# A change to a kernel

A Trainium2 kernel in raw Bass. Each change is traced through the code before it is run; then its result is given, and at the end why.

## The inputs

The reference program's inputs, by name, type and shape:

~~~text
x: float32 [50000, 256]
src: int32 [50000]
dst: int32 [50000]
edge_type_2: int32 [50000]
L0_gnn_W_rel: float32 [2, 256, 256]
L0_gnn_b_rel: float32 [2, 256]
L0_gnn_W_ih: float32 [1024, 256]
L0_gnn_b_ih: float32 [1024]
L0_gnn_b_hh: float32 [1024]
L0_gnn_W1: float32 [128, 256]
L0_gnn_b1: float32 [128]
L0_gnn_W2: float32 [128, 128]
L0_gnn_b2: float32 [128]
L0_gnn_W3: float32 [256, 128]
L0_gnn_b3: float32 [256]
~~~

## The kernel

This version passes the check below. Parts that the changes do not touch are left out, as marked.

~~~python
import concourse.bass as bass
from concourse import mybir
from contextlib import ExitStack
F32 = mybir.dt.float32
F16 = mybir.dt.float16
I32 = mybir.dt.int32
ALU = mybir.AluOpType
ACT = mybir.ActivationFunctionType
P = 128
D = 256
KH = D // P
NODES = 50000
# ... lines 13 to 15 left out
BLOCKS = 4
ROWS = 125
COLS = EDGES // BLOCKS // ROWS
PAIR = 2 * P
BLOCK_PAIRS = (ROWS * COLS + 2 * (PAIR - 1)) // PAIR
BLOCK_TILES = 2 * BLOCK_PAIRS
BLOCK_SLOTS = BLOCK_PAIRS * PAIR
PAIRS = BLOCKS * BLOCK_PAIRS
TILES = 2 * PAIRS
# ... lines 25 to 27 left out
PARTS = 3
SRC_LOW, DST_LOW = 5, 10
DST_HIGH = NODES.bit_length() - DST_LOW
# ... lines 31 to 36 stand in the diff
AGG_PART = AGG_ROWS // P * D
# ... lines 38 to 44 stand in the diff
CHUNKS = 6
WEIGHT_LOADS = 14
CHUNK_ROWS = [0, 512, 768, 128, 640, 896]
# ... lines 48 to 59 stand in the diff
    def slot(self, ring):
        assert self.unroll % ring == 0
        return self.u % ring
    def turn(self, ring):
        return self.j * (self.unroll // ring) + self.u // ring
# ... lines 65 to 70 stand in the diff
    def within(self, count):
        return not isinstance(self.j, int) or 0 <= self.n < count
# ... lines 73 to 86 stand in the diff
        ctx.enter_context(nc.allow_non_contiguous_dma(reason="bias columns, once"))
        def sb(name, shape, dt=F32):
            return ctx.enter_context(nc.sbuf_tensor(name, shape, dt))
        def sem(name):
            return ctx.enter_context(nc.semaphore(name))
        bank = [ctx.enter_context(nc.psum_tensor(f"bank{i}", [P, 512], F32)) for i in range(8)]
        agg = nc.dram_tensor("agg", (AGG_ROWS, D), F32).ap()
        dst_rows = nc.dram_tensor("dst_rows", (TILES, P), F32).ap()
        iotaf = sb("iotaf", [P, P])
        part_id = sb("part_id", [P, 1])
        ident = sb("ident", [P, P])
        ones = sb("ones", [P, P])
        ones16 = sb("ones16", [P, PAIR], F16)
        earlier = sb("earlier", [P, SAME_BLOCKS, P], F16)
# ... lines 101 to 103 left out
        src_slot = sb("src_slot", [P, TILES], I32)
        dst_slot = sb("dst_slot", [P, TILES])
        pair_rel = sb("pair_rel", [1, PAIRS], I32)
        REL_W = KH * 2 * D
        relT = sb("relT", [P, NUM_REL * REL_W], F16)
        relT_v = relT[:, :].rearrange("p (r k s o) -> p r k s o", r=NUM_REL, k=KH, s=2)
        ihT = sb("ihT", [P, KH, 2, CHUNKS * P], F16)
        w1T = sb("w1T", [P, 2, KH * RH], F16)
        w2T = sb("w2T", [P, 2, RH], F16)
        w3T = sb("w3T", [P, 2, D], F16)
        brel_parts = sb("brel_parts", [P, NUM_REL * D], F16)
# ... lines 115 to 129 left out
        s_hi = sb("s_hi", [P, 2, KH * PAIR], F16)
        s_lo = sb("s_lo", [P, 2, KH * PAIR], F16)
        h_hi = sb("h_hi", [P, 2, KH * PAIR], F16)
        h_lo = sb("h_lo", [P, 2, KH * PAIR], F16)
        m_hi = sb("m_hi", [P, 4, 2 * D], F16)
        m_lo = sb("m_lo", [P, 4, 2 * D], F16)
        same = sb("same", [P, 2, SAME_BLOCKS, P], F16)
        same_before = sb("same_before", [P, 2, SAME_BLOCKS, P], F16)
        count_tmp = sb("count_tmp", [P, 2, SAME_BLOCKS, P], F16)
        before = sb("before", [P, 4, 2])
# ... lines 140 to 143 left out
        def tmp(name, shape, dt=F32):
            return prep_ctx.enter_context(nc.sbuf_tensor(name, shape, dt))
        upper = tmp("upper", [P, P])
        zeros = tmp("zeros", [P, ZERO_W])
        edge_i = tmp("edge_i", [ROWS, 3, BLOCKS, COLS], I32)
        rel_f = tmp("rel_f", [ROWS, BLOCKS, COLS])
        is_rel = tmp("is_rel", [ROWS, 2, BLOCKS, COLS])
        cum = tmp("cum", [ROWS, 2, BLOCKS, COLS])
        row_total = tmp("row_total", [ROWS, 2 * BLOCKS])
        prefix = tmp("prefix", [P, 4 * BLOCKS])
        slot_a = tmp("slot_a", [ROWS, BLOCKS, COLS])
        slot_b = tmp("slot_b", [ROWS, BLOCKS, COLS])
        slot_i = tmp("slot_i", [ROWS, BLOCKS, COLS], I32)
        tile_i = tmp("tile_i", [ROWS, BLOCKS, COLS], I32)
        tile16 = tmp("tile16", [ROWS, BLOCKS * COLS], F16)
        lane16 = tmp("lane16", [ROWS, BLOCKS * COLS], F16)
        parts_i = tmp("parts_i", [ROWS, PARTS, BLOCKS * COLS], I32)
        mixed_i = tmp("mixed_i", [ROWS, 2, BLOCKS * COLS], I32)
        dst_1 = tmp("dst_1", [ROWS, BLOCKS * COLS], I32)
# ... lines 163 to 171 stand in the diff
        dst_plus = tmp("dst_plus", [P, BLOCKS * BLOCK_TILES])
        dst_mark = tmp("dst_mark", [P, BLOCKS * BLOCK_TILES])
        dst_row_sb = tmp("dst_row_sb", [BLOCK_TILES, BLOCKS, P])
        rel_nat = tmp("rel_nat", [P, NUM_REL, KH, D])
        ih_nat = tmp("ih_nat", [P, CHUNKS, D])
        w1_nat = tmp("w1_nat", [P, D])
        w2_nat = tmp("w2_nat", [P, RH])
        w3_nat = tmp("w3_nat", [P, KH, RH])
        brel_row = tmp("brel_row", [2, NUM_REL * D])
        brel_hi = tmp("brel_hi", [2, NUM_REL * D], F16)
        prep_ctx.close()
        agg_in = sb("agg_in", [P, 2, UT, D])
        a_hi = sb("a_hi", [P, 2, KH, UNIT], F16)
        a_lo = sb("a_lo", [P, 2, KH, UNIT], F16)
# ... lines 186 to 191 left out
        hn_hi = sb("hn_hi", [P, 2, KH, UNIT], F16)
        hn_lo = sb("hn_lo", [P, 2, KH, UNIT], F16)
        x1 = sb("x1", [P, UNIT])
        x1_hi = sb("x1_hi", [P, UNIT], F16)
        x1_lo = sb("x1_lo", [P, UNIT], F16)
        x2 = sb("x2", [P, UNIT])
        x2_hi = sb("x2_hi", [P, UNIT], F16)
        x2_lo = sb("x2_lo", [P, UNIT], F16)
        y = sb("y", [P, 2, UT, D])
        edges_in = sem("edges_in")
# ... lines 202 to 208 stand in the diff
        prefix_read = sem("prefix_read")
        hot_is_ready = sem("hot_is_ready")
        iota_ready = sem("iota_ready")
        hot_ready = sem("hot_ready")
        hot_last_ready = sem("hot_last_ready")
        hot_used = sem("hot_used")
        block_placed = sem("block_placed")
        block_out = sem("block_out")
        pair_rel_ready = sem("pair_rel_ready")
        src_slots_ready = sem("src_slots_ready")
        dst_slots_ready = sem("dst_slots_ready")
# ... lines 220 to 225 stand in the diff
        w_lo = sem("w_lo")
        bias_ready = sem("bias_ready")
        src_loaded = [sem(f"src_loaded{i}") for i in range(8)]
# ... lines 229 to 240 left out
        s_hi_ready = sem("s_hi_ready")
        s_ready = sem("s_ready")
# ... lines 243 to 278 left out
        def weight_groups():
# ... lines 280 to 284 left out
            for k in range(KH):
                for part in range(2):
                    cs = range(part * CHUNKS // 2, (part + 1) * CHUNKS // 2)
                    cols = slice(part * half, (part + 1) * half)
# ... lines 289 to 294 left out
            return groups
        GROUPS = weight_groups()
        W_BANK = [bank[4 + g % 4] for g in range(len(GROUPS))]
# ... lines 298 to 309 stand in the diff
            return t[bass.ds(unit_rows(u), UNIT), :].rearrange("(p t) d -> p t d", t=UT)
        block = ctx.enter_context(nc.Block())
        @block.sync
        def _(sp):
            for i, t in enumerate((src, dst, rel)):
                sp.dma_start(edge_i[:, i, :, :], t.rearrange("(b p c) -> p b c", b=BLOCKS, c=COLS)).then_inc(edges_in, 16)
            for r in range(NUM_REL):
                sp.dma_start(rel_nat[:, r, :, :], w_rel[r, :, :].rearrange("(c p) i -> p c i", p=P)).then_inc(weights_in, 16)
            for c in range(CHUNKS // KH):
                row = CHUNK_ROWS[c]
                sp.dma_start(ih_nat[:, c::CHUNKS // KH, :],
                             w_ih[row:row + D, :].rearrange("(h p) i -> p h i", p=P)).then_inc(weights_in, 16)
            sp.dma_start(w1_nat[:, :], w1).then_inc(weights_in, 16)
            sp.dma_start(w2_nat[:, :], w2).then_inc(weights_in, 16)
            sp.dma_start(w3_nat[:, :, :], w3.rearrange("(c p) i -> p c i", p=P)).then_inc(weights_in, 16)
            sp.wait_ge(zero_tile, 1)
            sp.wait_ge(edges_in, 48)
# ... lines 327 to 347 stand in the diff
                    wait_from(sp, same_ready, (g.n - 1) * 2)
# ... lines 349 to 354 stand in the diff
                k = at + 2
                if k.within(UNITS):
                    wait_from(sp, a_turned, k.n - 1)
                    sp.dma_start(agg_in[:, k.slot(2), :, :], unit_view(agg, k.n)).then_inc(agg_loaded[k.slot(2)], 16)
                k = at - 3
                if k.within(UNITS):
                    sp.wait_ge(x_added[k.slot(2)], 16 * (k.turn(2) + 1))
                    if isinstance(k.n, int) and k.n == UNITS - 1:
                        sp.wait_ge(stored[(k - 1).slot(2)], 16 * ((k - 1).turn(2) + 1))
                    sp.dma_start(unit_view(out, k.n), y[:, k.slot(2), :, :]).then_inc(stored[k.slot(2)], 16)
            run_steps(sp, -2, last=UNITS + 3, step=node_step, **NODE_RUN)
            for s in range(2):
                sp.wait_ge(stored[s], 16 * len(range(s, UNITS, 2)))
        @block.gpsimd
        def _(pool):
# ... lines 370 to 380 left out
            def step(at):
                if not at.odd:
                    return
                k = at - 4
                if k.within(PAIRS):
# ... lines 386 to 392 stand in the diff
                    for t in range(QUAD):
                        e = k - 1 + t // 2
                        nc.gpsimd.indirect_dma_start(
                            out=agg[:, :],
                            out_offset=bass.IndirectOffsetOnAxis(ap=scatter_idx[:, e.slot(8), t % 2:t % 2 + 1], axis=0),
                            in_=summed[:, g.slot(4), t, :], in_offset=None, compute_op=ALU.add).then_inc(scattered, 16)
                for k in (at + 7, at + 8):
                    if k.within(PAIRS):
                        pool.wait_ge(src_loaded[k.slot(8)], 16 * (k.turn(8) + 1))
                        wait_from(pool, normed, k.n - 7)
                        pool.sem_inc(gathers_cleared, 1)
                        for t in range(2):
                            nc.gpsimd.indirect_dma_start(
                                out=xg[:, k.slot(8), t, :], out_offset=None, in_=x[:, :],
                                in_offset=bass.IndirectOffsetOnAxis(ap=src_ring[:, k.slot(8), t:t + 1], axis=0)
                            ).then_inc(gathered[k.slot(8)], 16)
            run_steps(pool, -8, last=PAIRS + 5, step=step, **EDGE_RUN)
            def node_step(at):
                k = at - 2
                if k.within(UNITS):
                    pool.wait_ge(y_ready, k.n + 1)
                    nc.gpsimd.dma_start(out=y[:, k.slot(2), :, :], in_=unit_view(x, k.n),
                                        accum_op=ALU.add).then_inc(x_added[k.slot(2)], 16)
            run_steps(pool, 2, last=UNITS + 2, step=node_step, **NODE_RUN)
        @block.scalar
        def _(act):
# ... lines 419 to 425 left out
            nc.scalar.copy(iota16[:, :, :], iotaf[0:ROWS, :].unsqueeze(2).to_broadcast([ROWS, P, BATCH])).then_inc(iota_ready, 1)
            for g, (_, targets) in enumerate(GROUPS):
                act.wait_ge(w_turned, g + 1)
                for lo, hi, to_hi, _, k in targets:
                    last = nc.scalar.copy(to_hi, part_view(W_BANK[g], lo, hi, k))
# ... lines 431 to 450 stand in the diff
                    g = k.quad
                    act.wait_ge(sum_done, g.n + 1)
                    wait_from(act, scattered, (g.n - 3) * 16 * QUAD)
                    for half in range(2):
                        nc.scalar.copy(summed[:, g.slot(4), half * 2:half * 2 + 2, :].rearrange("p t d -> p (t d)"),
                                       B_G[half][:, :]).then_inc(summed_ready, 1)
# ... lines 457 to 463 stand in the diff
                    for t in range(2):
                        blocks = same_span(2 * k.odd + t)
                        last = nc.scalar.activation(count_tmp[:, k.quad.slot(2), blocks, :],
                                                    same_before[:, k.quad.slot(2), blocks, :], ACT.Copy,
                                                    accum_out=before[:, k.slot(4), t:t + 1])
                    last.then_inc(before_ready, 1)
                k = at + 2
                if k.within(PAIRS):
                    act.wait_ge(var_ready, k.n + 1)
                    nc.scalar.activation(std[:, k.slot(2), :], mean_var[:, k.slot(4), :, 1], ACT.Sqrt,
                                         bias=eps[:, 0:1]).then_inc(std_ready, 1)
                k = at - 1
                if k.within(PAIRS):
                    act.wait_ge(h_done, k.n + 1)
                    nc.scalar.activation(h_hi[:, k.slot(2), :], B_H[k.slot(2)][:, :], ACT.Relu).then_inc(h_hi_ready, 1)
                k = at + 1
                if k.within(PAIRS):
                    act.wait_ge(shift_ready, k.n + 1)
                    for t in range(2):
# ... lines 483 to 488 stand in the diff
                    nc.scalar.activation(m_hi[:, k.slot(4), :], B_M[k.slot(2)][:, :], ACT.Relu).then_inc(m_hi_ready, 1)
            run_steps(act, -2, last=PAIRS + 5, step=step, **EDGE_RUN)
            def gate(k, c):
# ... lines 492 to 500 left out
            def node_step(at):
                if at.within(UNITS):
# ... lines 503 to 506 left out
                if k.within(UNITS):
                    act.wait_ge(x1_done, k.n + 1)
                    nc.scalar.activation(x1[:, :], N_X[:, :], ACT.Relu, bias=b1_col[:, 0:1]).then_inc(x1_f_ready, 1)
                if at.within(UNITS):
                    gate(at, 3)
                k = at + 1
                if k.within(UNITS):
# ... lines 514 to 516 left out
                if at.within(UNITS):
                    gate(at, 4)
                k = at - 1
                if k.within(UNITS):
                    act.wait_ge(x2_done, k.n + 1)
                    nc.scalar.activation(x2[:, :], N_X[:, :], ACT.Relu, bias=b2_col[:, 0:1]).then_inc(x2_f_ready, 1)
# ... lines 523 to 527 left out
        def _(dve):
            done = [0]
            def chained(ins):
                done[0] += 1
                ins.then_inc(prep, 1)
                dve.wait_ge(prep, done[0])
            nc.vector.memset(zeros[:, :], 0.0).then_inc(zero_tile, 1)
# ... lines 535 to 562 left out
            nc.vector.tensor_copy(prefix[:, :], bank[0][:, 0:4 * BLOCKS]).then_inc(prefix_read, 1)
            dve.wait_ge(prefix_read, 1)
            nc.vector.tensor_tensor(pair_rel[:, :].rearrange("p (b q) -> p b q", b=BLOCKS), pair_start[:, :, :],
                                    prefix[0:1, 2 * BLOCKS:3 * BLOCKS].unsqueeze(2).to_broadcast([1, BLOCKS, BLOCK_PAIRS]),
                                    ALU.is_ge).then_inc(pair_rel_ready, 1)
            for b in range(BLOCKS):
                nc.vector.tensor_scalar(slot_a[:, b, :], cum[:, 0, b, :], prefix[0:ROWS, b:b + 1],
                                        -1.0 - BLOCK_SLOTS, ALU.add, ALU.add)
                last = nc.vector.tensor_scalar(slot_b[:, b, :], cum[:, 1, b, :], prefix[0:ROWS, BLOCKS + b:BLOCKS + b + 1],
                                               -1.0, ALU.add, ALU.mult)
            chained(last)
            nc.vector.tensor_tensor(slot_a[:, :, :], slot_a[:, :, :], is_rel[:, 0, :, :], ALU.mult)
            chained(nc.vector.tensor_tensor(slot_b[:, :, :], slot_b[:, :, :], is_rel[:, 1, :, :], ALU.mult))
            chained(nc.vector.scalar_tensor_tensor(out=slot_i[:, :, :].rearrange("p b c -> p (b c)"),
                                                   in0=slot_a[:, :, :].rearrange("p b c -> p (b c)"),
                                                   scalar=float(BLOCK_SLOTS),
                                                   in1=slot_b[:, :, :].rearrange("p b c -> p (b c)"),
                                                   op0=ALU.add, op1=ALU.add))
            chained(nc.vector.tensor_scalar(tile_i[:, :, :], slot_i[:, :, :], 7, None, ALU.arith_shift_right))
            chained(nc.vector.tensor_copy(tile16[:, :], tile_i[:, :, :].rearrange("p b c -> p (b c)")))
            chained(nc.vector.tensor_scalar(tile_i[:, :, :], slot_i[:, :, :], P - 1, None, ALU.bitwise_and))
            nc.vector.tensor_copy(parts16[:, :, :], parts_i[:, 0:PARTS - 1, :])
            nc.vector.tensor_copy(last_part[:, :], parts_i[:, PARTS - 1, :])
            chained(nc.vector.tensor_copy(lane16[:, :], tile_i[:, :, :].rearrange("p b c -> p (b c)")))
            for g, (_, targets) in enumerate(GROUPS):
                dve.wait_ge(w_hi, g + 1)
                for lo, hi, to_hi, to_lo, k in targets:
                    last = nc.vector.tensor_tensor(to_lo, part_view(W_BANK[g], lo, hi, k), to_hi, ALU.subtract)
                last.then_inc(w_lo, 1)
            dve.wait_ge(weights_in, 16 * WEIGHT_LOADS)
            nc.vector.tensor_tensor(gate_b[:, :], bih_col[:, :], bhh_col[:, :], ALU.add)
            chained(nc.vector.tensor_copy(brel_hi[:, :], brel_row[:, :]))
            chained(nc.vector.tensor_tensor(brel_parts[0:2, :], brel_row[:, :], brel_hi[:, :], ALU.subtract))
# ... lines 596 to 644 stand in the diff
                    dve.wait_ge(stats_ready, k.n + 1)
                k = at - 3
                if k.within(PAIRS):
                    dve.wait_ge(m_hi_ready, k.n + 1)
                    nc.vector.scalar_tensor_tensor(out=m_lo[:, k.slot(4), :], in0=B_M[k.slot(2)][:, :], scalar=0.0,
# ... lines 650 to 652 left out
                if k.within(PAIRS):
                    for t in range(2):
                        last = nc.vector.bn_aggr(mean_var[:, k.slot(4), t, :], stats[:, k.slot(2), t, :])
                    last.then_inc(var_ready, 1)
# ... lines 657 to 665 stand in the diff
                    dve.wait_ge(dst_loaded[g.slot(2)], 16 * (g.turn(2) + 1))
                    if not at.within(PAIRS):
                        wait_from(dve, sum_done, g.n - 1)
                    for t in range(2):
                        blocks = same_span(2 * k.odd + t)
                        last = nc.vector.tensor_scalar(same[:, g.slot(2), blocks, :].rearrange("p a b -> p (a b)"),
                                                       dst_ring[:, g.slot(2), 0:(2 * k.odd + t + 1) * P],
                                                       dst_slot[:, bass.ds(k.n * 2 + t, 1)], None, ALU.is_equal)
                    last.then_inc(same_ready, 1)
                k = at - 1
                if k.within(PAIRS):
                    dve.wait_ge(h_hi_ready, k.n + 1)
                    nc.vector.scalar_tensor_tensor(out=h_lo[:, k.slot(2), :], in0=B_H[k.slot(2)][:, :], scalar=0.0,
# ... lines 679 to 681 left out
                if k.within(PAIRS):
# ... lines 683 to 685 left out
                if k.within(PAIRS):
                    dve.wait_ge(before_ready, k.n + 1)
                    nc.vector.scalar_tensor_tensor(out=idx_f[:, k.slot(4), :], in0=before[:, k.slot(4), :], scalar=SPARE,
                                                   in1=dst_slot[:, bass.ds(k.n * 2, 2)], op0=ALU.mult,
                                                   op1=ALU.add).then_inc(idx_f_ready, 1)
                k = at + 2
                if k.within(PAIRS):
                    dve.wait_ge(rstd_ready, k.n + 1)
                    nc.vector.scalar_tensor_tensor(out=shift[:, k.slot(2), :], in0=mean_var[:, k.slot(4), :, 0], scalar=-1.0,
                                                   in1=rstd[:, k.slot(2), :], op0=ALU.mult,
                                                   op1=ALU.mult).then_inc(shift_ready, 1)
                k = at + 3
                if k.within(PAIRS):
# ... lines 699 to 703 left out
                if k.within(PAIRS):
                    dve.wait_ge(same_ready, k.n + 1)
                    blocks = slice(same_span(2 * k.odd).start, same_span(2 * k.odd + 1).stop)
                    nc.vector.tensor_tensor(same_before[:, k.quad.slot(2), blocks, :].rearrange("p a b -> p (a b)"),
# ... lines 708 to 713 stand in the diff
                    if not k.odd:
                        wait_from(dve, scattered, (k.quad.n - 3) * 16 * QUAD)
                    nc.vector.tensor_tensor(scatter_idx[:, k.slot(8), :], idx_f[:, k.slot(4), :], spare_row[:, 2 * k.odd:2 * k.odd + 2],
                                            ALU.min).then_inc(idx_ready, 1)
            run_steps(dve, -3, last=PAIRS + 4, step=step, **EDGE_RUN)
            def cell_of(k, half):
                dve.wait_ge(gate_ready, k.n * CHUNKS + half * 3 + 2)
                nc.vector.tensor_tensor(cell[:, half, :], g_i[:, half, :], g_g[:, half, :], ALU.mult).then_inc(cell_ready, 1)
            def hidden(k, half):
                dve.wait_ge(tcell_ready, k.n * KH + half + 1)
                nc.vector.tensor_tensor(hn[:, half, :], g_o[:, half, :], tcell[:, half, :], ALU.mult).then_inc(hn_f_ready, 1)
# ... lines 725 to 731 left out
            def result(k, part):
                rows = slice(part * UT // 2, (part + 1) * UT // 2)
# ... lines 734 to 736 left out
                ins = nc.vector.tensor_tensor(y[:, k.slot(2), rows, :],
                                              N_Y[part][:, :].rearrange("p (t d) -> p t d", t=UT // 2),
                                              b3_all[:, :].unsqueeze(1).to_broadcast([P, UT // 2, D]), ALU.add)
                if part == 1:
                    ins.then_inc(y_ready, 1)
            def node_step(at):
# ... lines 743 to 762 left out
                if k.within(UNITS):
                    for h in range(KH):
                        dve.wait_ge(a_hi_ready, k.n * KH + h + 1)
                        last = nc.vector.scalar_tensor_tensor(out=a_lo[:, k.slot(2), h, :], in0=N_T[h][:, :],
                                                              scalar=AGG_SCALE, in1=a_hi[:, k.slot(2), h, :],
                                                              op0=ALU.mult, op1=ALU.subtract)
                    last.then_inc(a_ready, 1)
                if at.within(UNITS):
                    cell_of(at, 1)
                k = at - 1
                if k.within(UNITS):
# ... lines 774 to 777 left out
                if at.within(UNITS):
# ... lines 779 to 781 left out
            run_steps(dve, -1, last=UNITS + 2, step=node_step, **NODE_RUN)
        @block.tensor
        def _(pe):
            pe.wait_ge(ident_ready, 1)
            pe.wait_ge(totals_ready, 1)
            nc.tensor.matmul(bank[0][:, 0:2 * BLOCKS], upper[0:ROWS, :], row_total[:, :], start=True, stop=True)
            nc.tensor.matmul(bank[0][:, 2 * BLOCKS:4 * BLOCKS], ones[0:ROWS, :], row_total[:, :],
                             start=True, stop=True).then_inc(prefix_ready, 1)
            pe.wait_ge(weights_in, 16 * WEIGHT_LOADS)
            for g, (blocks, _) in enumerate(GROUPS):
                wait_from(pe, w_lo, g - 3)
# ... lines 793 to 830 stand in the diff
            def step(at):
                older, newer = (at - 2).within(PAIRS), (at - 1).within(PAIRS)
                rel_of = {}
                if older or newer:
                    first = at - 2 if older else at - 1
                    _, values = nc.values_load_multi_w_load_instructions(
                        pair_rel[0:1, bass.ds(first.n, older + newer)], engines=[mybir.EngineType.PE], min_val=0, max_val=1)
                    rel_of = dict(zip(([2] if older else []) + ([1] if newer else []), values))
# ... lines 839 to 848 stand in the diff
                if k.within(PAIRS):
                    r = rel_of[1]
                    pe.wait_ge(s_ready, k.n + 1)
                    for m in range(KH):
                        ps = B_H[k.slot(2)][:, m * PAIR:(m + 1) * PAIR]
                        nc.tensor.matmul(ps, brel_parts[:, bass.ds(r * D + m * P, P)], ones16[:, :], start=True, stop=False)
                        todo = []
                        for kk in range(KH):
                            w = [relT[:, bass.ds(r * REL_W + (kk * 2 + s) * D + m * P, P)] for s in range(2)]
                            v = [t[:, k.slot(2), kk * PAIR:(kk + 1) * PAIR] for t in (s_hi, s_lo)]
# ... lines 859 to 863 left out
                if k.within(PAIRS):
                    r = rel_of[2]
                    pe.wait_ge(h_ready, k.n + 1)
                    for t in range(2):
                        ps = B_M[k.slot(2)][:, t * D:(t + 1) * D]
                        nc.tensor.matmul(ps, ones16[:, 0:P], brel_parts[:, bass.ds(r * D, D)], start=True, stop=False)
                        todo = []
                        for kk in range(KH):
                            c = kk * PAIR + t * P
                            w = [relT[:, bass.ds(r * REL_W + (kk * 2 + s) * D, D)] for s in range(2)]
# ... lines 874 to 879 left out
                if k.within(PAIRS) and k.odd:
# ... lines 881 to 884 left out
                    for to in range(QUAD):
                        ps = B_G[to // 2][:, (to % 2) * D:(to % 2 + 1) * D]
# ... lines 887 to 889 left out
                            todo += [(same[:, g.slot(2), same_span(t).start + to, :], m[:, e.slot(4), (t % 2) * D:(t % 2 + 1) * D])
                                     for m in (m_hi, m_lo)]
# ... lines 892 to 897 stand in the diff
                wait_from(pe, gate_ready, k.n * CHUNKS + c - 2)
                if c == 0:
# ... lines 900 to 908 left out
            def turn_agg(k):
                pe.wait_ge(agg_loaded[k.slot(2)], 16 * (k.turn(2) + 1))
                wait_from(pe, a_ready, k.n)
                for h in range(KH):
                    for t in range(UT):
                        last = nc.tensor.transpose(N_T[h][:, t * P:(t + 1) * P],
                                                   agg_in[:, k.slot(2), t, h * P:(h + 1) * P], ident[:, :])
# ... lines 916 to 983 left out
~~~

## The check

Each version is built for the chip and then run in the instruction-level simulator with its race detector on. The run must end, and the outputs must be finite and agree with the reference within bounds. A version can fail by a data race, a semaphore race, a deadlock, NaN or inf, wrong values, a read of memory that it has not written, or a refusal by the build. The simulator fills memory that was never written with NaN and refuses most reads of bytes that still belong to an earlier tile.

## Change 1, to the kernel above

~~~diff
--- before.py
+++ after.py
@@ -31,6 +31,10 @@
 assert max(NODES.bit_length() - SRC_LOW, SRC_LOW + DST_HIGH, DST_LOW) <= 11
 BATCH = 4
 BATCHES = COLS // BATCH
+HOT_SLOTS = 4
+PLACE_FROM = [None, 8, 56, 104]
+DECODE_AT = [None, 32, 80, 128]
+assert all(DECODE_AT[b] - PLACE_FROM[b] == BATCHES - 1 for b in range(1, BLOCKS))
 SPARE = 65536.0
 FAR = 1.0e6
 AGG_ROWS = (-(-(NODES + QUAD * P) // P) + 1) * P
@@ -38,7 +42,8 @@
 ZERO_REPS = 48
 ZERO_W = AGG_PART // ZERO_REPS
 assert ZERO_W * ZERO_REPS == AGG_PART
-ZERO_DMAS = 6
+ZERO_DMAS = 24
+ZERO_EARLY = 11
 UNIT = 512
 UT = UNIT // P
 UNITS = -(-NODES // UNIT)
@@ -48,12 +53,12 @@
 RH = D // 2
 AGG_SCALE = 2.0 ** -6
 class At:
-    def __init__(self, j, u, unroll):
-        self.j, self.u, self.unroll = j, u, unroll
+    def __init__(self, j, u, unroll, near=0):
+        self.j, self.u, self.unroll, self.near = j, u, unroll, near
     def __add__(self, off):
-        return At(self.j, self.u + off, self.unroll)
+        return At(self.j, self.u + off, self.unroll, self.near)
     def __sub__(self, off):
-        return At(self.j, self.u - off, self.unroll)
+        return At(self.j, self.u - off, self.unroll, self.near)
     @property
     def n(self):
         return self.j * self.unroll + self.u
@@ -65,6 +70,14 @@
     @property
     def odd(self):
         return self.u % 2
+    def is_(self, n):
+        return isinstance(self.j, int) and self.n == n
+    def batch(self):
+        for b in range(1, BLOCKS):
+            first = self.near + self.u
+            if PLACE_FROM[b] <= first < PLACE_FROM[b] + BATCHES:
+                return b, self.n - PLACE_FROM[b] + b * BATCHES, (first - PLACE_FROM[b] + b * BATCHES) % HOT_SLOTS
+        return None
     @property
     def quad(self):
         return At(self.j, self.u // 2, self.unroll // 2)
@@ -73,14 +86,19 @@
 def wait_from(eng, sem, value):
     if not isinstance(value, int) or value > 0:
         eng.wait_ge(sem, value)
-def run_steps(eng, first, loop_from, loop_to, last, unroll, step):
-    for n in range(first, loop_from):
+def run_steps(eng, first, loops, last, unroll, step):
+    n = first
+    for lo, hi in loops:
+        while n < lo:
+            step(At(0, n, unroll))
+            n += 1
+        with eng.Fori(lo // unroll, hi // unroll) as j:
+            for u in range(unroll):
+                step(At(j, u, unroll, lo))
+        n = hi
+    while n < last:
         step(At(0, n, unroll))
-    with eng.Fori(loop_from // unroll, loop_to // unroll) as j:
-        for u in range(unroll):
-            step(At(j, u, unroll))
-    for n in range(loop_to, last):
-        step(At(0, n, unroll))
+        n += 1
 def build(nc, x, src, dst, rel, w_rel, b_rel, w_ih, b_ih, b_hh, w1, b1, w2, b2, w3, b3, out):
     ctx = ExitStack()
     with ctx:
@@ -163,9 +181,9 @@
         parts16 = tmp("parts16", [ROWS, PARTS - 1, BLOCKS * COLS], F16)
         last_part = tmp("last_part", [ROWS, BLOCKS * COLS])
         iota16 = tmp("iota16", [ROWS, P, BATCH], F16)
-        hot_lane = tmp("hot_lane", [ROWS, 2, P, BATCH], F16)
-        hot_is = tmp("hot_is", [ROWS, 2, BLOCK_TILES, BATCH], F16)
-        hot_tile = tmp("hot_tile", [ROWS, 2, PARTS, BLOCK_TILES, BATCH], F16)
+        hot_lane = tmp("hot_lane", [ROWS, HOT_SLOTS, P, BATCH], F16)
+        hot_is = tmp("hot_is", [ROWS, HOT_SLOTS, BLOCK_TILES, BATCH], F16)
+        hot_tile = tmp("hot_tile", [ROWS, HOT_SLOTS, PARTS, BLOCK_TILES, BATCH], F16)
         placed = tmp("placed", [P, PARTS, BLOCKS * BLOCK_TILES], I32)
         src_rest = tmp("src_rest", [P, BLOCKS * BLOCK_TILES], I32)
         dst_high = tmp("dst_high", [P, BLOCKS * BLOCK_TILES], I32)
@@ -202,7 +220,7 @@
         weights_in = sem("weights_in")
         consts = sem("consts")
         zero_tile = sem("zero_tile")
-        agg_zeroed = sem("agg_zeroed")
+        agg_zeroed = [sem(f"agg_zeroed{i}") for i in range(2)]
         prep = sem("prep")
         totals_ready = sem("totals_ready")
         prefix_ready = sem("prefix_ready")
@@ -220,6 +238,7 @@
         dst_turned = sem("dst_turned")
         dst_row_ready = sem("dst_row_ready")
         dst_rows_stored = sem("dst_rows_stored")
+        bank_cleared = sem("bank_cleared")
         ident_ready = sem("ident_ready")
         w_turned = sem("w_turned")
         w_hi = sem("w_hi")
@@ -298,12 +317,14 @@
         def part_view(b, lo, hi, k):
             v = b[:, lo:hi]
             return v.rearrange("p (k o) -> p k o", k=k) if k > 1 else v
-        B_T, B_H, B_M, B_G = (bank[0:2], bank[2:4], bank[4:6], bank[6:8])
+        B_T, B_P, B_H, B_M, B_G = (bank[0], bank[1], bank[2:4], bank[4:6], bank[6:8])
         N_T, N_C, N_X, N_Y = (bank[0:2], bank[2:5], bank[5], bank[6:8])
-        EDGE_RUN = dict(loop_from=16, loop_to=PAIRS - 16, unroll=8)
-        NODE_RUN = dict(loop_from=4, loop_to=UNITS - 4, unroll=2)
+        EDGE_RUN = dict(loops=((16, 32), (40, 56), (56, 80), (88, 104), (104, 128), (136, PAIRS - 16)), unroll=8)
+        NODE_RUN = dict(loops=((4, UNITS - 4),), unroll=2)
         def same_span(t):
             return slice(t * (t + 1) // 2, (t + 1) * (t + 2) // 2)
+        ROWS_COL = PARTS * BLOCK_TILES
+        assert ROWS_COL + P <= 512
         def unit_rows(u):
             return min(u * UNIT, NODES - UNIT) if isinstance(u, int) else u * UNIT
         def unit_view(t, u):
@@ -327,21 +348,34 @@
             sp.wait_ge(weights_in, 16 * WEIGHT_LOADS)
             agg_z = agg.rearrange("(p r) d -> p (r d)", p=P).rearrange("p (n w) -> p n w", w=ZERO_W)
             per = ZERO_REPS // ZERO_DMAS
-            for i in range(ZERO_DMAS):
+            def zero_piece(i):
+                if i >= 2:
+                    sp.wait_ge(agg_zeroed[i % 2], 16 * (i // 2))
                 sp.dma_start(agg_z[:, i * per:(i + 1) * per, :],
-                              zeros[:, :].unsqueeze(1).to_broadcast([P, per, ZERO_W])).then_inc(agg_zeroed, 16)
+                             zeros[:, :].unsqueeze(1).to_broadcast([P, per, ZERO_W])).then_inc(agg_zeroed[i % 2], 16)
+            def store_rows(b):
+                sp.wait_ge(dst_row_ready, b + 1)
+                sp.dma_start(dst_rows[b * BLOCK_TILES:(b + 1) * BLOCK_TILES, :],
+                             dst_row_sb[:, b, :]).then_inc(dst_rows_stored, 16)
+            for i in range(ZERO_EARLY):
+                zero_piece(i)
             sp.wait_ge(src_slots_ready, 1)
             def step(at):
+                for b in range(1, BLOCKS):
+                    if at.is_(DECODE_AT[b] + 4):
+                        sp.wait_ge(src_slots_ready, b + 1)
+                    if at.is_(DECODE_AT[b] + 6):
+                        store_rows(b)
+                    if at.is_(DECODE_AT[b] + 7):
+                        sp.wait_ge(dst_rows_stored, 16 * (b + 1))
                 k = at + 10
                 if k.within(PAIRS):
                     wait_from(sp, gathered[k.slot(8)], k.turn(8) * 32)
                     sp.dma_start(src_ring[:, k.slot(8), :],
                                  src_slot[:, bass.ds(k.n * 2, 2)]).then_inc(src_loaded[k.slot(8)], 16)
                 k = at
-                if isinstance(k.n, int) and k.n == 0:
-                    sp.wait_ge(dst_row_ready, 1)
-                    sp.dma_start(dst_rows.rearrange("(b t) p -> t b p", b=BLOCKS),
-                                 dst_row_sb[:, :, :]).then_inc(dst_rows_stored, 16)
+                if at.is_(0):
+                    store_rows(0)
                     sp.wait_ge(dst_rows_stored, 16)
                 if k.within(PAIRS) and not k.odd:
                     g = k.quad
@@ -349,6 +383,9 @@
                     sp.dma_start(dst_ring[:, g.slot(2), :],
                                  dst_rows[bass.ds(g.n * QUAD, QUAD), :].rearrange("t p -> (t p)").partition_broadcast(P)
                                  ).then_inc(dst_loaded[g.slot(2)], 16)
+                for i in range(ZERO_EARLY, ZERO_DMAS):
+                    if at.is_(i - ZERO_EARLY - 3):
+                        zero_piece(i)
             run_steps(sp, -10, last=PAIRS, step=step, **EDGE_RUN)
             sp.wait_ge(scattered, 32 * PAIRS)
             def node_step(at):
@@ -386,7 +423,8 @@
                     g = k.quad
                     pool.wait_ge(idx_ready, k.n + 1)
                     if isinstance(k.n, int) and g.n == 0:
-                        pool.wait_ge(agg_zeroed, 16 * ZERO_DMAS)
+                        for i in range(2):
+                            pool.wait_ge(agg_zeroed[i], 8 * ZERO_DMAS)
                     pool.wait_ge(summed_ready, (g.n + 1) * 2)
                     wait_from(pool, scattered, g.n * 16 * QUAD)
                     pool.sem_inc(scatters_cleared, 1)
@@ -431,20 +469,18 @@
                 last.then_inc(w_hi, 1)
             def times_last_part(n, q):
                 act.wait_ge(hot_is_ready, n + 1)
-                wait_from(act, hot_used, n - 1)
+                wait_from(act, hot_used, n - HOT_SLOTS + 1)
                 for c in range(BATCH):
                     last = nc.scalar.activation(hot_tile[:, q, PARTS - 1, :, c], hot_is[:, q, :, c], ACT.Copy,
                                                 scale=last_part[:, bass.ds(n * BATCH + c, 1)])
                 last.then_inc(hot_last_ready, 1)
-            for n in range(2):
-                times_last_part(n, n % 2)
-            with act.Fori(1, BLOCKS * BATCHES // 2) as g:
-                for q in range(2):
-                    times_last_part(g * 2 + q, q)
-            for b in range(BLOCKS):
+            def copy_block(b):
                 act.wait_ge(block_placed, b + 1)
                 nc.scalar.copy(placed[:, :, b * BLOCK_TILES:(b + 1) * BLOCK_TILES],
-                               bank[b][:, 0:PARTS * BLOCK_TILES].rearrange("p (n t) -> p n t", n=PARTS)).then_inc(block_out, 1)
+                               B_P[:, 0:PARTS * BLOCK_TILES].rearrange("p (n t) -> p n t", n=PARTS)).then_inc(block_out, 1)
+            for n in range(BATCHES):
+                times_last_part(n, n % HOT_SLOTS)
+            copy_block(0)
             def step(at):
                 k = at - 4
                 if k.within(PAIRS) and k.odd:
@@ -457,7 +493,7 @@
                 k = at
                 if k.within(PAIRS):
                     act.wait_ge(s_turned, k.n + 1)
-                    nc.scalar.activation(s_hi[:, k.slot(2), :], B_T[k.slot(2)][:, :], ACT.Relu).then_inc(s_hi_ready, 1)
+                    nc.scalar.activation(s_hi[:, k.slot(2), :], B_T[:, :], ACT.Relu).then_inc(s_hi_ready, 1)
                 k = at - 3
                 if k.within(PAIRS):
                     act.wait_ge(same_before_ready, k.n + 1)
@@ -483,6 +519,12 @@
                         last = nc.scalar.activation(xn[:, k.slot(2), t, :], xg[:, k.slot(8), t, :], ACT.Identity,
                                                     bias=shift[:, k.slot(2), t:t + 1], scale=rstd[:, k.slot(2), t:t + 1])
                     last.then_inc(normed, 1)
+                for b in range(1, BLOCKS):
+                    if at.is_(DECODE_AT[b] + 2):
+                        copy_block(b)
+                if at.batch():
+                    _, n, q = at.batch()
+                    times_last_part(n, q)
                 k = at - 2
                 if k.within(PAIRS):
                     act.wait_ge(m_done, k.n + 1)
@@ -596,49 +638,41 @@
             nc.vector.tensor_copy(brel_parts[0:1, :], brel_hi[0:1, :]).then_inc(bias_ready, 1)
             def over(ap, width):
                 return ap.unsqueeze(1).to_broadcast([ROWS, width, BATCH])
-            def is_tile(n, q):
-                wait_from(dve, hot_ready, n - 1)
-                wait_from(dve, hot_last_ready, n - 1)
+            def hot_batch(n, q):
+                wait_from(dve, hot_last_ready, n - HOT_SLOTS + 1)
                 nc.vector.tensor_tensor(hot_is[:, q, :, :], iota16[:, 0:BLOCK_TILES, :],
                                         over(tile16[:, bass.ds(n * BATCH, BATCH)], BLOCK_TILES),
                                         ALU.is_equal).then_inc(hot_is_ready, 1)
-            def times_parts(n, q):
+                wait_from(dve, hot_used, n - HOT_SLOTS + 1)
+                nc.vector.tensor_tensor(hot_lane[:, q, :, :], iota16[:, :, :],
+                                        over(lane16[:, bass.ds(n * BATCH, BATCH)], P), ALU.is_equal)
                 dve.wait_ge(hot_is_ready, n + 1)
-                wait_from(dve, hot_used, n - 1)
                 nc.vector.tensor_tensor(hot_tile[:, q, 0:PARTS - 1, :, :],
                                         hot_is[:, q, :, :].unsqueeze(1).to_broadcast([ROWS, PARTS - 1, BLOCK_TILES, BATCH]),
                                         parts16[:, :, bass.ds(n * BATCH, BATCH)].unsqueeze(2).to_broadcast(
-                                            [ROWS, PARTS - 1, BLOCK_TILES, BATCH]), ALU.mult)
-                nc.vector.tensor_tensor(hot_lane[:, q, :, :], iota16[:, :, :],
-                                        over(lane16[:, bass.ds(n * BATCH, BATCH)], P),
-                                        ALU.is_equal).then_inc(hot_ready, 1)
+                                            [ROWS, PARTS - 1, BLOCK_TILES, BATCH]), ALU.mult).then_inc(hot_ready, 1)
+            def decode_block(b):
+                t = slice(b * BLOCK_TILES, (b + 1) * BLOCK_TILES)
+                dve.wait_ge(block_out, b + 1)
+                nc.vector.tensor_scalar(src_rest[:, t], placed[:, 1, t], DST_HIGH, None, ALU.arith_shift_right)
+                chained(nc.vector.tensor_scalar(dst_high[:, t], placed[:, 1, t], (1 << DST_HIGH) - 1, None, ALU.bitwise_and))
+                nc.vector.scalar_tensor_tensor(out=src_slot[:, t], in0=placed[:, 0, t], scalar=float(1 << SRC_LOW),
+                                               in1=src_rest[:, t], op0=ALU.mult, op1=ALU.add).then_inc(src_slots_ready, 1)
+                chained(nc.vector.scalar_tensor_tensor(out=dst_plus[:, t], in0=dst_high[:, t], scalar=float(1 << DST_LOW),
+                                                       in1=placed[:, 2, t], op0=ALU.mult, op1=ALU.add))
+                chained(nc.vector.tensor_scalar(dst_mark[:, t], dst_plus[:, t], 0.0, FAR, ALU.is_equal, ALU.mult))
+                nc.vector.scalar_tensor_tensor(out=dst_slot[:, t], in0=dst_plus[:, t], scalar=-1.0,
+                                               in1=dst_mark[:, t], op0=ALU.add, op1=ALU.add).then_inc(dst_slots_ready, 1)
+            def copy_rows(b):
+                dve.wait_ge(dst_turned, b + 1)
+                nc.vector.tensor_copy(dst_row_sb[:, b, :],
+                                      B_P[0:BLOCK_TILES, ROWS_COL:ROWS_COL + P]).then_inc(dst_row_ready, 1)
+                dve.wait_ge(dst_slots_ready, b + 1)
             dve.wait_ge(iota_ready, 1)
-            is_tile(0, 0)
-            for n in range(2):
-                is_tile(n + 1, (n + 1) % 2)
-                times_parts(n, n % 2)
-            with dve.Fori(1, BLOCKS * BATCHES // 2 - 1) as g:
-                for q in range(2):
-                    is_tile(g * 2 + q + 1, (q + 1) % 2)
-                    times_parts(g * 2 + q, q)
-            is_tile(BLOCKS * BATCHES - 1, 1)
-            for n in range(BLOCKS * BATCHES - 2, BLOCKS * BATCHES):
-                times_parts(n, n % 2)
-            dve.wait_ge(block_out, BLOCKS)
-            nc.vector.tensor_scalar(src_rest[:, :], placed[:, 1, :], DST_HIGH, None, ALU.arith_shift_right)
-            chained(nc.vector.tensor_scalar(dst_high[:, :], placed[:, 1, :], (1 << DST_HIGH) - 1, None, ALU.bitwise_and))
-            nc.vector.scalar_tensor_tensor(out=src_slot[:, :], in0=placed[:, 0, :], scalar=float(1 << SRC_LOW),
-                                           in1=src_rest[:, :], op0=ALU.mult, op1=ALU.add).then_inc(src_slots_ready, 1)
-            chained(nc.vector.scalar_tensor_tensor(out=dst_plus[:, :], in0=dst_high[:, :], scalar=float(1 << DST_LOW),
-                                                   in1=placed[:, 2, :], op0=ALU.mult, op1=ALU.add))
-            chained(nc.vector.tensor_scalar(dst_mark[:, :], dst_plus[:, :], 0.0, FAR, ALU.is_equal, ALU.mult))
-            nc.vector.scalar_tensor_tensor(out=dst_slot[:, :], in0=dst_plus[:, :], scalar=-1.0,
-                                           in1=dst_mark[:, :], op0=ALU.add, op1=ALU.add).then_inc(dst_slots_ready, 1)
-            dve.wait_ge(dst_turned, 1)
-            for b in range(BLOCKS):
-                last = nc.vector.tensor_copy(dst_row_sb[:, b, :], bank[4][0:BLOCK_TILES, b * P:(b + 1) * P])
-            last.then_inc(dst_row_ready, 1)
-            dve.wait_ge(dst_slots_ready, 1)
+            for n in range(BATCHES):
+                hot_batch(n, n % HOT_SLOTS)
+            decode_block(0)
+            copy_rows(0)
             def step(at):
                 k = at + 2
                 if k.within(PAIRS):
@@ -657,9 +691,12 @@
                 k = at
                 if k.within(PAIRS):
                     dve.wait_ge(s_hi_ready, k.n + 1)
-                    nc.vector.scalar_tensor_tensor(out=s_lo[:, k.slot(2), :], in0=B_T[k.slot(2)][:, :], scalar=0.0,
+                    nc.vector.scalar_tensor_tensor(out=s_lo[:, k.slot(2), :], in0=B_T[:, :], scalar=0.0,
                                                    in1=s_hi[:, k.slot(2), :], op0=ALU.max,
                                                    op1=ALU.subtract).then_inc(s_ready, 1)
+                if at.batch():
+                    _, n, q = at.batch()
+                    hot_batch(n, q)
                 k = at - 2
                 if k.within(PAIRS):
                     g = k.quad
@@ -708,6 +745,11 @@
                                             same[:, k.quad.slot(2), blocks, :].rearrange("p a b -> p (a b)"),
                                             earlier[:, blocks, :].rearrange("p a b -> p (a b)"),
                                             ALU.mult).then_inc(same_before_ready, 1)
+                for b in range(1, BLOCKS):
+                    if at.is_(DECODE_AT[b] + 3):
+                        decode_block(b)
+                    if at.is_(DECODE_AT[b] + 5):
+                        copy_rows(b)
                 k = at - 3
                 if k.within(PAIRS):
                     dve.wait_ge(idx_f_ready, k.n + 1)
@@ -793,38 +835,30 @@
                 for i, w in enumerate(blocks):
                     last = nc.tensor.transpose(W_BANK[g][:, i * P:(i + 1) * P], w, ident[:, :])
                 last.then_inc(w_turned, 1)
-            def place(n, b, q):
+            def place(n, q):
                 pe.wait_ge(hot_ready, n + 1)
                 pe.wait_ge(hot_last_ready, n + 1)
                 for c in range(BATCH):
-                    last = nc.tensor.matmul(bank[b][:, 0:PARTS * BLOCK_TILES], hot_lane[:, q, :, c],
+                    last = nc.tensor.matmul(B_P[:, 0:PARTS * BLOCK_TILES], hot_lane[:, q, :, c],
                                             hot_tile[:, q, :, :, c].rearrange("p n t -> p (n t)"), start=False, stop=False)
                 last.then_inc(hot_used, 1)
-            def clear(b, start):
-                return nc.tensor.matmul(bank[b][:, 0:PARTS * BLOCK_TILES], zeros[:, 0:P],
+            def clear(start):
+                return nc.tensor.matmul(B_P[:, 0:PARTS * BLOCK_TILES], zeros[:, 0:P],
                                         zeros[:, 0:PARTS * BLOCK_TILES], start=start, stop=not start)
+            def turn_rows(b):
+                pe.wait_ge(dst_slots_ready, b + 1)
+                nc.tensor.transpose(B_P[0:BLOCK_TILES, ROWS_COL:ROWS_COL + P],
+                                    dst_slot[:, b * BLOCK_TILES:(b + 1) * BLOCK_TILES], ident[:, :]).then_inc(dst_turned, 1)
             pe.wait_ge(zero_tile, 1)
             pe.wait_ge(prefix_read, 1)
-            for b in range(BLOCKS):
-                clear(b, True)
-                first, end = b * BATCHES, (b + 1) * BATCHES
-                if first % 2:
-                    place(first, b, 1)
-                with pe.Fori((first + 1) // 2, end // 2) as g:
-                    for q in range(2):
-                        place(g * 2 + q, b, q)
-                if end % 2:
-                    place(end - 1, b, 0)
-                clear(b, False).then_inc(block_placed, 1)
+            clear(True)
+            for n in range(BATCHES):
+                place(n, n % HOT_SLOTS)
+            clear(False).then_inc(block_placed, 1)
             pe.wait_ge(w_lo, len(GROUPS))
-            pe.wait_ge(dst_slots_ready, 1)
-            for b in range(BLOCKS):
-                last = nc.tensor.transpose(bank[4][0:BLOCK_TILES, b * P:(b + 1) * P],
-                                           dst_slot[:, b * BLOCK_TILES:(b + 1) * BLOCK_TILES], ident[:, :])
-            last.then_inc(dst_turned, 1)
+            turn_rows(0)
             pe.wait_ge(bias_ready, 1)
             pe.wait_ge(pair_rel_ready, 1)
-            pe.wait_ge(dst_row_ready, 1)
             def products(parts):
                 (a_h, a_l), (b_h, b_l) = parts
                 return (a_h, b_h), (a_l, b_h), (a_h, b_l)
@@ -839,10 +873,11 @@
                 k = at
                 if k.within(PAIRS):
                     pe.wait_ge(normed, k.n + 1)
+                    wait_from(pe, s_ready, k.n)
                     for h in range(KH):
                         for t in range(2):
                             c = h * PAIR + t * P
-                            last = nc.tensor.transpose(B_T[k.slot(2)][:, c:c + P],
+                            last = nc.tensor.transpose(B_T[:, c:c + P],
                                                        xn[:, k.slot(2), t, h * P:(h + 1) * P], ident[:, :])
                     last.then_inc(s_turned, 1)
                 k = at - 1
@@ -892,6 +927,18 @@
                         for i, (lhs, rhs) in enumerate(todo):
                             last = nc.tensor.matmul(ps, lhs, rhs, start=i == 0, stop=i == len(todo) - 1)
                     last.then_inc(sum_done, 1)
+                for b in range(1, BLOCKS):
+                    if at.is_(PLACE_FROM[b] - 1 if b == 1 else DECODE_AT[b - 1] + 6):
+                        pe.wait_ge(dst_row_ready, b)
+                        pe.wait_ge(block_out, b)
+                        clear(True)
+                    if at.is_(DECODE_AT[b] + 2):
+                        clear(False).then_inc(block_placed, 1)
+                    if at.is_(DECODE_AT[b] + 4):
+                        turn_rows(b)
+                if at.batch():
+                    _, n, q = at.batch()
+                    place(n, q)
             run_steps(pe, 0, last=PAIRS + 4, step=step, **EDGE_RUN)
             pe.wait_ge(summed_ready, PAIRS)
             def chunk(k, c):
~~~

### Trace

1. The diff in order.
- Constants: `HOT_SLOTS = 4`, `PLACE_FROM`, `DECODE_AT`, an assert on them; `ZERO_DMAS` 6 to 24, `ZERO_EARLY = 11`.
- `At`: new field `near`, new `is_`, new `batch`.
- `run_steps`: a list of loops with straight steps between.
- `hot_lane`, `hot_is`, `hot_tile`: ring 2 to 4.
- `agg_zeroed` becomes two semaphores; `bank_cleared` is new.
- `B_T` becomes bank 0 alone, `B_P` bank 1; `EDGE_RUN` has six loops; `ROWS_COL`.
- SP: `zero_piece`, `store_rows`, waits at decode steps.
- Pool: waits on both `agg_zeroed`.
- ACT: `copy_block`, `times_last_part` inside steps, `B_T[:, :]`.
- DVE: `hot_batch`, `decode_block`, `copy_rows`, spread over steps.
- PE: `place`, `clear`, `turn_rows` on bank 1; `wait_from(pe, s_ready, k.n)`; the pre-loop `dst_row_ready` wait goes.

2. Sizes. The assert needs 32-8 = 24 = `BATCHES - 1`, so BATCHES = 25, COLS = 100. BLOCK_PAIRS = (12500+510)//256 = 50, BLOCK_TILES = 100, PAIRS = 200. `ROWS_COL` = 300, and 300+128 = 428 <= 512. AGG_ROWS = 396*128, ZERO_W = 2112, `per` = 48/24 = 2. The hot buffers grow from 8448 to 16896 bytes per partition. The SBUF total cannot be formed, as buffer lines are left out.

3. Do the loops cover the steps? All bounds divide by 8: (16,32), (40,56), (56,80), (88,104), (104,128), (136,184). Straight steps are those below 16, then 32..39, 80..87, 128..135, and 184 on. `is_` fires only on integer `j`: targets 7, 34..39, 82..87, 130..135 and SP's -3..9 are all straight. None is lost.

4. Is `batch` right in a loop? It tests the first trip's number `near + u`. Loop (16,32): 16..23 lies in [8,33), and the last step 31 does too; step 32 is straight and gives n = 32-8+25 = 49, slot 49 % 4 = 1. Loops (56,80) and (104,128) lie in [56,81) and [104,129), with straight steps 80 and 128. The other loops touch no window. A trip adds 8 to n, and 8 % 4 = 0, so the slot is constant. Block 1 runs n = 25..49, block 2 50..74, block 3 75..99: every batch once.

5. Hot ring. Before writing `hot_is` slot q, DVE has `wait_from(dve, hot_last_ready, n - HOT_SLOTS + 1)`, so ACT has finished batch n-4. Before `hot_lane` and `hot_tile`, `hot_used` >= n-3 covers PE's reads of batch n-4. ACT waits the same `hot_used` before writing part 2, which is disjoint from DVE's parts 0 and 1. PE waits both `hot_ready` and `hot_last_ready` at n+1. `hot_lane` carries no increment but precedes `hot_tile` on DVE's FIFO queue, whose increment PE awaits. The reuse is guarded.

6. Does bank 1 collide? The Trainium skill's PSUM page makes two engines in one bank an error even at disjoint columns, so columns 300..427 give no shelter. For block 1:
- PE step 34: `clear(False)` raises `block_placed` to 2.
- ACT step 34 copies after that wait; `block_out` = 2.
- DVE step 35 decodes after `block_out` 2; `dst_slots_ready` = 2.
- PE step 36: `turn_rows` waits `dst_slots_ready` 2, hence after ACT's read.
- DVE step 37 copies after `dst_turned` 2; `dst_row_ready` = 2.
- PE step 38 waits `dst_row_ready` 2 and `block_out` 2, then `clear(True)`.
The five accesses form one chain. Block 0 follows the same chain, with step 7 waiting values 1.

7. Written bits. `clear(True)` clears the bank's bits, writes zeros in columns 0..299 and sets them; places use `start=False` and add. A transpose disturbing the bits comes only after the block was copied, and the next block starts with `clear(True)`. While the group is open other PE work goes to banks 0 and 2..7, which the bank-wide clear does not reach. Sums are intact.

8. Single `B_T`. PE writes pair k after `s_ready` >= k. `s_ready` comes from DVE's read of `B_T`, itself behind `s_hi_ready` from ACT's read. Both readers of pair k-1 are finished. The prefix in bank 0 was read before PE passed `prefix_read`. No overlap.

9. Zero pieces. Piece i waits `agg_zeroed[i % 2]` >= 16*(i//2), so one DMA per semaphore is in flight; i = 23 waits 176. Each ends at 12*16 = 192 = 8*24, the Pool's wait. This respects the DMA page's warning on two in-flight DMAs sharing a semaphore.

10. Can Pool's wait for zeros deadlock? The first scatter is at Pool step 5 (k = 1), before gathers 12 and 13. The last piece is issued in SP step 9. SP step 9 loads pair 19, needing `gathered[3]` >= 64, thus pair 11, issued in Pool step 3. SP step 10 would need pair 12, but comes after piece 23. SP step 8 loads quad 4 and needs `same_ready` 6, pair 5, done in DVE step 7. The largest printed DVE lead is `at + 3`, pair 10 there, gathered in Pool step 3. It fits with no slack, and closes.

11. Block data before first use. SP step 36 waits `src_slots_ready` 2; the first block 1 source load is pair 50 at step 40. Rows are stored at step 38, completion awaited at 39, first read at step 50 (quad 25 = row 100). Blocks 2 and 3: source loads at steps 90 and 140 against waits at 84 and 132; rows at 100 and 150 against 87 and 135. The old layout row b*100+t is kept by `store_rows`.

12. Do in-step waits cycle? DVE's hot batch waits only for batches three back. ACT step 34 blocks on PE step 34; PE there needs `normed` 35 from ACT step 33, `s_ready` and `h_lo` from DVE step 33, `m_lo` from DVE step 34 behind `m_hi` from ACT step 33, and earlier bank releases. Nothing printed needs ACT work after `copy_block(1)`. DVE 35, PE 36, DVE 37 and SP 38 each look back a step. SP stalled at 36 has already loaded source pair 45 and quad 17; DVE step 35 uses pair 38 and quad 16. No cycle in the printed lines; some PE waits are left out.

13. Preparation memory now lives into the edge loop and is overlaid by `agg_in` and later buffers. SP loads `agg_in` only after `scattered` reaches 32*PAIRS. Block 3's `zeros`, `hot_*`, `placed` and `dst_row_sb` uses feed `block_placed`, `dst_slots_ready` and `dst_rows_stored`, on which scatters from pair 150 depend. Bank 1's last DVE read (step 133) precedes the same chain, and PE's node phase waits `summed_ready`.

14. `decode_block` keeps its chained waits on `prep`, once per emitted block since its steps are straight. `copy_rows` ends with the `dst_slots_ready` wait that orders DVE's later reads. Operands are legal: ACT and DVE read PSUM, PE writes it, and no DMA or Pool operand is PSUM. `bank_cleared` has no printed use and costs one semaphore.

15. Weighing. No printed line fails. The riskiest new access is PE's `clear(True)` on bank 1 at steps 7, 38 and 86 against ACT's and DVE's reads; `pe.wait_ge(dst_row_ready, b)` with `pe.wait_ge(block_out, b)` closes it. The tightest timing is the zero pieces against Pool's first scatter, closed by pair 11's gather in Pool step 3. The remaining doubt lies in left-out waits and space. The forecast is a pass.

Verdict before the run: it passes the check (chance of passing: 80 in 100).

### Result

The version passed the check. It also gave the right result on a Trainium2 chip.

## Why change 1 passed

A near version failed with a semaphore race:

~~~text
SemaphoreRace: SP (I-69) waits for semaphore $104 agg_zeroed >= 16, which can be met by SP (I-66) (incremented it to 16) and also by SP (I-67) (incremented it to 32): on hardware the wait may pass after either.
~~~

From that version to this one (the hunks that bear on the fault; 6 others are left out):

~~~diff
--- before.py
+++ after.py
@@ -351,7 +351,7 @@
             def zero_piece(i):
                 if i >= 2:
-                    sp.wait_ge(agg_zeroed, 16 * (i - 1))
+                    sp.wait_ge(agg_zeroed[i % 2], 16 * (i // 2))
                 sp.dma_start(agg_z[:, i * per:(i + 1) * per, :],
-                             zeros[:, :].unsqueeze(1).to_broadcast([P, per, ZERO_W])).then_inc(agg_zeroed, 16)
+                             zeros[:, :].unsqueeze(1).to_broadcast([P, per, ZERO_W])).then_inc(agg_zeroed[i % 2], 16)
             def store_rows(b):
                 sp.wait_ge(dst_row_ready, b + 1)
@@ -936,6 +937,6 @@
                     if at.is_(DECODE_AT[b] + 4):
                         turn_rows(b)
-                if (at - 2).batch():
-                    _, n, q = (at - 2).batch()
+                if at.batch():
+                    _, n, q = at.batch()
                     place(n, q)
             run_steps(pe, 0, last=PAIRS + 4, step=step, **EDGE_RUN)
~~~

The change cuts the zero fill into 24 DMAs and, unlike the passing kernel before it, waits between them. That earlier kernel used one `agg_zeroed` with six DMAs and a single wait for the full total, which only all six can meet.

The near version kept one semaphore and waited `16 * (i - 1)`. At i = 2 that is 16, with pieces 0 and 1 both in flight. The message shows this: SP I-69 waits for 16, which I-66 or I-67 may meet. The rule comes from the message, and the Trainium skill's DMA page agrees: one semaphore per in-flight slot, since two DMAs sharing one mix their counts.

Here `sp.wait_ge(agg_zeroed[i % 2], 16 * (i // 2))` waits for every earlier piece on that semaphore before issuing the next. For i = 2 it is 16 on semaphore 0, raised only by piece 0. Each semaphore ends at 192, the value Pool awaits.

`at.is_(i - ZERO_EARLY - 3)` matters too. Without the 3, `at.is_(i - ZERO_EARLY)` would issue piece 23 at SP step 12; the near version's own line is not printed. SP step 10 needs pair 12's gather, which Pool issues in step 5 after its wait for all zeros: a likely deadlock, not run. The shift puts piece 23 in step 9.

The trace in hindsight. One count is off: step 12 says that DVE's hot batch waits for batches three back, but a wait for `n - HOT_SLOTS + 1` completed batches reaches only through batch n-4, four back, as step 5 has it. The conclusion of step 12 does not hang on it. Step 9 decided it: it found one DMA in flight per semaphore, recounted as 176 awaited at i = 23 and 192 at the end, which is just what the near version lacked. Step 10 found the other edge: SP step 9 needs pair 11 from Pool step 3, while step 10 would need pair 12. That is zero slack, and it explains the shift by three, though the step had no near version to compare. The final step ranked another access as riskiest, but kept the zero pieces as the tightest timing. The space sum in step 2 and the cycle checks in steps 10 and 12 rested partly on left-out lines; the simulator pass settles them for the build and simulated run, and the chip run gave the right result.

To carry over. When one counted wait over several DMAs is split into waits between them, check that each wait value can be met by only one set of increments, and that the last DMA is issued before its queue blocks on work that awaits them all.
